# A change to a kernel

A Trainium2 kernel in raw Bass. Each change is traced through the code before it is run; then its result is given, and at the end why.

## The inputs

From the reference program:

~~~python
kernel_name = 'mk_seq_preln_d1_jaxref_r8_93c2b7'
_drawn_inputs = setup_inputs
def setup_inputs(seed: int=0):
    np.random.seed(seed)
    _w = jnp.asarray
    def _L0_attn_setup():
        import jax, jax.numpy as jnp
        import numpy as np
        B, T, D = (2, 256, 128)
        H, DH = (16, 64)
        BASE = 10000.0
        def _rotate_half(u):
            u1, u2 = (u[..., :u.shape[-1] // 2], u[..., u.shape[-1] // 2:])
            return jnp.concatenate((-u2, u1), axis=-1)
        def _rope_cos_sin(seq_len, dim, dtype):
            inv_freq = 1.0 / BASE ** (jnp.arange(0, dim, 2, dtype=jnp.float32) / dim)
            t = jnp.arange(seq_len, dtype=jnp.float32)
            freqs = jnp.einsum('i,j->ij', t, inv_freq)
            emb = jnp.concatenate((freqs, freqs), axis=-1)
            return (emb.astype(dtype), jnp.cos(emb).astype(dtype), jnp.sin(emb).astype(dtype))
        key = jax.random.key(seed)
        k1, k2, k3 = jax.random.split(key, 3)
        x = jax.random.normal(k1, (B, T, D), dtype=jnp.float32)
        qkv_w = jax.random.normal(k2, (3 * H * DH, D), dtype=jnp.float32) * np.sqrt(2.0 / (3 * H * DH))
        out_w = jax.random.normal(k3, (D, H * DH), dtype=jnp.float32) * np.sqrt(2.0 / D)
        return {'x': x, 'qkv_w': qkv_w, 'out_w': out_w}
    _L0_attn_in = _L0_attn_setup()
    def _L0_ffn_setup():
        import jax, jax.numpy as jnp
        import numpy as np
        CAPACITY_FACTOR = 1.25
        key = jax.random.key(seed)
        ks = jax.random.split(key, 6)
        B, S, H, E = (4, 512, 128, 8)
        scale = 1.0 / np.sqrt(H)
        return {'tokens': jax.random.normal(ks[0], (B, S, H), dtype=jnp.float32), 'gate_w': jax.random.normal(ks[1], (E, H), dtype=jnp.float32) * scale, 'w1': jax.random.normal(ks[2], (E, H, H), dtype=jnp.float32) * scale, 'b1': jax.random.normal(ks[3], (E, H), dtype=jnp.float32) * 0.01, 'w2': jax.random.normal(ks[4], (E, H, H), dtype=jnp.float32) * scale, 'b2': jax.random.normal(ks[5], (E, H), dtype=jnp.float32) * 0.01}
    _L0_ffn_in = _L0_ffn_setup()
    _d = {'L0_attn_x': _L0_attn_in['x'], 'L0_attn_qkv_w': _L0_attn_in['qkv_w'], 'L0_attn_out_w': _L0_attn_in['out_w'], 'L0_ffn_gate_w': _L0_ffn_in['gate_w'], 'L0_ffn_w1': _L0_ffn_in['w1'], 'L0_ffn_b1': _L0_ffn_in['b1'], 'L0_ffn_w2': _L0_ffn_in['w2'], 'L0_ffn_b2': _L0_ffn_in['b2']}
    _x0 = _d['L0_attn_x']
    _d['L0_attn_x'] = jax.random.normal(jax.random.fold_in(jax.random.key(seed), 1), (2, 1024, 128), dtype=_x0.dtype)
    del _x0
    return _d
def setup_inputs(seed=0):
    import zlib
    import numpy as np
    out = dict(_drawn_inputs(seed))
    spreads = {}
    factors = {}
    for name, (base, spread) in spreads.items():
        noise = np.random.default_rng([zlib.crc32(name.encode()), seed]).standard_normal(out[name].shape)
        drawn = base * np.exp(spread * noise) if base else spread * noise
        out[name] = jnp.asarray(drawn.astype(out[name].dtype))
    for name, factor in factors.items():
        out[name] = (out[name] * factor).astype(out[name].dtype)
    return out
~~~

## The kernel

This version passes the check below. Parts that the changes do not touch are left out, as marked.

~~~python
from contextlib import ExitStack
import concourse.bass as bass
from concourse import mybir
F32 = mybir.dt.float32
F32R = mybir.dt.float32r
BF16 = mybir.dt.bfloat16
I32 = mybir.dt.int32
ALU = mybir.AluOpType
ACT = mybir.ActivationFunctionType
AX = mybir.AxisListType
P = 128
MASKED = -3.0e38
EPS = 1e-5
UNITS = [(0, 0), (0, 1), (1, 0), (1, 1)]
KT = [4, 8, 4, 8]
# ... lines 16 to 20 left out
X_STEP = 4
J_STEP = 8
def step_order():
# ... lines 24 to 31 left out
    order = []
    for n, (u, ki) in enumerate(events):
        order.append(("T", u, ki))
        order.append(("PV", 1 if n < LAG else 0, *events[n - LAG]))
        ahead = 1 if u == 3 else 0
        if UNITS[u][1] == 1:
            if ki < 4:
                order.append(("S", ahead, (u + 1) % 4, ki))
            if ki == 7:
                order.append(("S", ahead, (u + 2) % 4, 0))
        elif ki < 3:
# ... lines 43 to 48 stand in the diff
    for item in order:
        if item[0] == "S" and item[3] < 3:
            held.append(item)
            continue
        out.append(item)
        if item[0] == "T":
            out += held
            held = []
# ... lines 57 to 62 stand in the diff
def bank_before(item, first, last):
    n, back = SHARED.index(item), 0
    while True:
        n -= 1
        if n < 0:
            if first:
# ... lines 69 to 74 left out
def attention_moe_kernel(nc, x, qkv_wT, out_wT, gate_wT, w1T, b1T, w2T, b2, cos, sin, ident_in, mask_in, lower_in, out):
    N, D = x.shape
    TILES = N // P
    B = 2
    QT = TILES // B
    E = gate_wT.shape[1]
    CAP = int(1.25 * N / E)
    PAIRS = qkv_wT.shape[1] // 384
    HEADS = 2 * PAIRS
    STEPS = 2 * PAIRS
    x_v = x.rearrange("(t p) d -> p t d", p=P)
    out_v = out.rearrange("(t p) d -> p t d", p=P)
    with ExitStack() as ctx:
        def sb(name, shape, dt=F32):
            return ctx.enter_context(nc.sbuf_tensor(name, shape, dt))
        def ps(name, shape, dt=F32):
            return ctx.enter_context(nc.psum_tensor(name, shape, dt))
        def sem(name):
            return ctx.enter_context(nc.semaphore(name))
        y = sb("y", [P, TILES, D])
        w_qkv = sb("w_qkv", [P, PAIRS * 384])
        w_out = sb("w_out", [P, HEADS, D])
        w_gate = sb("w_gate", [P, E])
        cos_s = sb("cos_s", [P, QT, 64])
        sin_s = sb("sin_s", [P, QT, 64])
        ident = sb("ident", [P, P])
        mask_f = sb("mask_f", [P, P])
        mask = sb("mask", [P, P], BF16)
        ident_b = sb("ident_b", [P, P], BF16)
        lower = sb("lower", [P, E, E])
        ones = sb("ones", [P, P])
# ... lines 106 to 112 stand in the diff
        xnT = sb("xnT", [P, N])
        qkv = sb("qkv", [P, QT, 384])
        roped = sb("roped", [P, QT, 256])
        rope_sin = sb("rope_sin", [P, 4, 256])
        qk_pair = sb("qk_pair", [P, 2, 2, 2, 512], F32R)
        q_st = sb("q_st", [P, 2, 2, 1024], F32R)
        k_st = sb("k_st", [P, 2, 2, 2, 1024], F32R)
        v_st = sb("v_st", [P, 2, QT, 2, P], F32R)
        p0 = sb("p0", [P, 1280])
        p1 = sb("p1", [P, 3328])
        pt_hi0 = sb("pt_hi0", [P, 1408], F32R)
        pt_lo0 = sb("pt_lo0", [P, 1408], F32R)
        pt_hi1 = sb("pt_hi1", [P, 3456], F32R)
        pt_lo1 = sb("pt_lo1", [P, 3456], F32R)
        neg_max = sb("neg_max", [P, S_STEP])
# ... lines 128 to 145 stand in the diff
        proj_done = sem("proj_done")
        qkv_ready = sem("qkv_ready")
        rope_part = sem("rope_part")
        rope_ready = sem("rope_ready")
        turned = sem("turned")
        qk_hi_ready = sem("qk_hi_ready")
        qk_ready = sem("qk_ready")
        spread = [sem(f"spread_half{hf}") for hf in range(2)]
# ... lines 154 to 165 left out
        y_added = sem("y_added")
        gate_done = sem("gate_done")
        gate_step = sem("gate_step")
        gate_exp = sem("gate_exp")
        gate_shift = sem("gate_shift")
        count_part = sem("count_part")
        count_done = sem("count_done")
# ... lines 173 to 177 left out
        f_e = sem("f_e")
        f_act = sem("f_act")
        f_step = sem("f_step")
        f_y = sem("f_y")
# ... lines 182 to 203 stand in the diff
        w2_s = qkv[:, 0, 128:256]
        hs = o_t[:, 0, :]
        flag = sb("flag", [P, 1], I32)
        def p_off(c, j):
            return sum((4 * c + i + 1) * P for i in range(j))
        def pt_cols(c, ki):
            start = 0
            for k in range(ki + 1):
                first = max(0, k - 4 * c)
# ... lines 213 to 223 left out
        def s_cols(u, j):
            wide = UNITS[u][1] == 1
            return s_ps[:, j % 2, :] if wide else s_ps[:, j % 2, 512 * (j // 2):512 * (j // 2) + 512]
        def at(per_step, p, b, i):
            return p * (2 * per_step) + (b * per_step + i)
        def run(eng, step):
            for b in range(B):
                step(0, b, b == 0, False)
            with eng.Fori(1, PAIRS - 1) as p:
                for b in range(B):
                    step(p, b, False, False)
            for b in range(B):
                step(PAIRS - 1, b, False, b == 1)
        def skipped(item, first, last):
# ... lines 238 to 256 stand in the diff
                    for k in range(2):
                        sp.wait_ge(qk_ready, at(X_STEP, p, b, 2 * hf + k + 1))
                        for h in range(2):
                            rows = slice(64 * h, 64 * h + 64)
                            for half in (slice(0, 64), slice(64, 128)):
                                if k:
                                    sp.dma_start(k_st[half, b, h, :, cols].bitcast(F32),
                                                 qk_pair[rows, hf, 1, :, :].bitcast(F32)).then_inc(spread[hf], 16)
# ... lines 265 to 277 left out
            with sp.If(kept):
                def load_expert(e):
# ... lines 280 to 282 left out
                    sp.dma_start(b2r, b2[bass.ds(e, 1)]).then_inc(fw_load, 16)
                load_expert(0)
                with sp.Fori(1, E) as e:
                    sp.wait_ge(f_add, e * 4)
                    load_expert(e)
                sp.wait_ge(f_add, 4 * E)
                sp.dma_start(out_v, y[:, :, :]).then_inc(stored, 16)
                sp.wait_ge(stored, 32)
# ... lines 291 to 313 stand in the diff
                                       ALU.mult).then_inc(rope_part, 1)
                    pool.wait_ge(rope_part, at(6, p, b, 3 * hf + 3))
                    pool.tensor_tensor(dst, dst, by_sin, ALU.add).then_inc(rope_ready, 1)
            def values(p, b, reused):
                v = qkv[:, :, 256:384].rearrange("p t (h d) -> p t h d", d=64)
                if reused:
                    pool.wait_ge(pv_done, at(4, p, b - 2, 4))
                dst = v_st[:, b, :, :, :]
                pool.tensor_tensor(dst[:, :, :, 0:64], v, ones[:, 0:1].unsqueeze(2).unsqueeze(3).to_broadcast(
# ... lines 323 to 346 stand in the diff
                    act.wait_ge(v_ready, at(1, p, b, 0))
                act.wait_ge(proj_done, at(J_STEP, p, b, t + 1))
                nc.scalar.activation(qkv[:, t, :], bank(("J", t))[:, 0:384], ACT.Copy).then_inc(qkv_ready, 1)
            def high(p, b, xi, first):
                hf, k = xi // 2, xi % 2
                if not first:
                    act.wait_ge(spread[hf], 16 * at(SPREADS, p, b, 0))
                act.wait_ge(turned, at(X_STEP, p, b, xi + 1))
                nc.scalar.activation(qk_pair[:, hf, k, 0, :], bank(("X", xi)), ACT.Copy,
                                     scale=1.0 if k else 0.125).then_inc(qk_hi_ready, 1)
            def exps(p, b, u, j, early):
                c = UNITS[u][1]
                w = (4 * c + j + 1) * P
                if j == 0 and not early:
                    act.wait_ge(pt_ready, at(T_STEP, p, b, [-8, 0, 4, 12][u]))
                act.wait_ge(max_ready, at(S_STEP, p, b, 4 * u + j + 1))
                o = p_off(c, j)
                nc.scalar.activation(probs[c][:, o:o + w], s_cols(u, j)[:, 0:w], ACT.Exp,
# ... lines 365 to 373 stand in the diff
                        _, u, ki = item
                        c = UNITS[u][1]
                        if ki == 0 and not (first and u < 2):
                            act.wait_ge(pv_done, at(4, p, b, u - 1))
                        act.wait_ge(pt_ready, at(T_STEP, p, b, T_OF[u] + ki + 1))
                        o, w, _, pad = pt_cols(c, ki)
                        nc.scalar.activation(pt_hi[c][:, o + pad:o + w], bank(item)[:, 0:w - pad],
                                             ACT.Copy).then_inc(pt_hi_ready, 1)
                    elif item[0] == "PV":
                        _, d, u, ki = item
                        if ki == KT[u] - 1:
                            if not (first and d == 0 and u < 2):
                                act.wait_ge(y_done, at(4, p, b - d, u - 1))
                            act.wait_ge(pv_done, at(4, p, b - d, u + 1))
                            nc.scalar.activation(o_t[:, u % 2, :], o_ps[:, :], ACT.Copy).then_inc(o_ready, 1)
                    elif item[0] == "S":
                        _, d, u, j = item
                        exps(p, b + d, u, j, first and d == 0 and u < 2)
                    elif item[0] == "J":
# ... lines 393 to 414 stand in the diff
                with act.Fori(0, E) as e:
                    act.wait_ge(fw_load, e * 64 + 64)
                    for g in range(4):
                        act.wait_ge(f_h, e * 4 + (g + 1))
                        nc.scalar.activation(z_s, o_ps[:, :], ACT.Identity, bias=b1c).then_inc(f_z, 1)
                        act.wait_ge(f_z, e * 4 + (g + 1))
                        nc.scalar.activation(e_s, z_s, ACT.Exp, scale=-1.0).then_inc(f_e, 1)
# ... lines 422 to 446 stand in the diff
                link[0] += 1
                dve.wait_ge(gate_step, link[0])
            def low(p, b, xi):
                hf, k = xi // 2, xi % 2
                dve.wait_ge(qk_hi_ready, at(X_STEP, p, b, xi + 1))
                nc.vector.scalar_tensor_tensor(out=qk_pair[:, hf, k, 1, :], in0=bank(("X", xi)),
                                               scalar=1.0 if k else 0.125, in1=qk_pair[:, hf, k, 0, :],
                                               op0=ALU.mult, op1=ALU.subtract).then_inc(qk_ready, 1)
# ... lines 455 to 459 left out
            def add_y(p, b, u, item):
                c = UNITS[u][1]
                dve.wait_ge(probs_ready, at(S_STEP, p, b, 4 * u + 4))
                nc.vector.reciprocal(inv_sum[:, u, :], row_sum[:, u, :]).then_inc(inv_ready, 1)
                dve.wait_ge(inv_ready, at(4, p, b, u + 1))
                dve.wait_ge(y_done, at(4, p, b, u + 1))
                for j in range(4):
                    rows = y[:, QT * (b % 2) + 4 * c + j, :]
                    ins = nc.vector.scalar_tensor_tensor(out=rows, in0=bank(item)[:, j * P:(j + 1) * P],
                                                         scalar=inv_sum[:, u, j:j + 1], in1=rows,
# ... lines 470 to 476 stand in the diff
                        _, u, ki = item
                        c = UNITS[u][1]
                        o, w, _, pad = pt_cols(c, ki)
                        dve.wait_ge(pt_hi_ready, at(T_STEP, p, b, T_OF[u] + ki + 1))
                        nc.vector.tensor_tensor(pt_lo[c][:, o + pad:o + w], bank(item)[:, 0:w - pad],
                                                pt_hi[c][:, o + pad:o + w], ALU.subtract).then_inc(pt_split, 1)
                    elif item[0] == "S":
                        maxes(p, b + item[1], item[2], item[3])
                    elif item[0] == "Y":
                        if not (first and item[1] == 0 and item[2] == 0):
                            dve.wait_ge(y_added, at(4, p, b - item[1], item[2]))
# ... lines 488 to 504 stand in the diff
            run(dve, step)
# ... lines 506 to 540 stand in the diff
                        dve.wait_ge(f_e, e * 4 + (g + 1))
                        nc.vector.tensor_scalar(e_s, e_s, 1.0, None, ALU.add).then_inc(f_step, 1)
                        dve.wait_ge(f_step, e * 8 + (2 * g + 1))
                        nc.vector.reciprocal(e_s, e_s).then_inc(f_step, 1)
                        dve.wait_ge(f_step, e * 8 + (2 * g + 2))
                        nc.vector.tensor_tensor(hs, z_s, e_s, ALU.mult).then_inc(f_act, 1)
                        dve.wait_ge(f_we, e + 1)
                        dve.wait_ge(f_y, e * 4 + (g + 1))
                        for j in range(4):
                            rows = y[:, 4 * g + j, :]
                            ins = nc.vector.scalar_tensor_tensor(out=rows, in0=m_ps[:, j * P:(j + 1) * P],
                                                                 scalar=we[:, 4 * g + j:4 * g + j + 1], in1=rows,
                                                                 op0=ALU.mult, op1=ALU.add)
                        ins.then_inc(f_add, 1)
                        dve.wait_ge(f_add, e * 4 + (g + 1))
# ... lines 556 to 569 stand in the diff
                elif item[0] == "J":
                    pe.wait_ge(qkv_ready, at(J_STEP, p, b, item[1] + 1))
                elif item[0] == "X":
                    pe.wait_ge(qk_ready, at(X_STEP, p, b, item[1] + 1))
                else:
                    pe.wait_ge(y_added, at(4, p, b, item[2] + 1))
# ... lines 576 to 582 stand in the diff
                taken(p, b - back + own, was)
            def project(p, b, t):
                w = w_qkv[:, bass.ds(p * 384, 384)] if b < 2 else w_qkv[:, bass.ds(p * 384 + 384, 384)]
                col = (QT * (b % 2) + t) * P
                nc.tensor.matmul(bank(("J", t))[:, 0:384], xnT[:, col:col + P], w, start=True, stop=True).then_inc(proj_done, 1)
            def turn(p, b, xi):
                hf, k = xi // 2, xi % 2
                pe.wait_ge(rope_ready, at(2, p, b, hf + 1))
                for t in range(4):
                    src = roped[:, 4 * hf + t, k * P:(k + 1) * P]
                    mm = nc.tensor.transpose(bank(("X", xi))[:, t * P:(t + 1) * P], src, ident[:, :])
                mm.then_inc(turned, 1)
            def scores(p, b, u, j, early):
# ... lines 596 to 604 left out
                for lo in range(0, width, 512):
# ... lines 606 to 609 left out
                    mm = nc.tensor.matmul(o, q, k_st[:, b % 2, h, 1, lo:hi], start=False, stop=not diag)
                mm = nc.tensor.matmul(s_cols(u, j)[:, qt * P:(qt + 1) * P], ident_b[:, :], mask[:, :],
                                      start=False, stop=True)
                mm.then_inc(scores_ready, 1)
            def values(p, b, u, ki):
                h, c = UNITS[u]
                pe.wait_ge(pt_split, at(T_STEP, p, b, T_OF[u] + ki + 1))
                o, w, first_col, _ = pt_cols(c, ki)
                v = v_st[:, b % 2, ki, h, :]
                last = ki == KT[u] - 1
                nc.tensor.matmul(o_ps[:, first_col:512], v, pt_hi[c][:, o:o + w], start=(ki == 0), stop=False)
                mm = nc.tensor.matmul(o_ps[:, first_col:512], v, pt_lo[c][:, o:o + w], start=False, stop=last)
                if last:
                    mm.then_inc(pv_done, 1)
            def output(p, b, u, item):
                h = UNITS[u][0]
                pe.wait_ge(o_ready, at(4, p, b, u + 1))
                head = p * 2 + h if b >= 0 else p * 2 + (h - 2)
                w = w_out[:, bass.ds(head, 1), :].rearrange("p a d -> p (a d)")
                for j in range(4):
                    mm = nc.tensor.matmul(bank(item)[:, j * P:(j + 1) * P], o_t[:, u % 2, j * P:(j + 1) * P], w,
# ... lines 631 to 637 stand in the diff
                        bank_free(p, b, item, first, last)
                    if item[0] == "T":
                        _, u, ki = item
                        c = UNITS[u][1]
                        if ki == 0:
                            pe.wait_ge(probs_ready, at(S_STEP, p, b, 4 * u + 4))
                        j0 = max(0, ki - 4 * c)
                        for j in range(j0, 4):
                            o = p_off(c, j) + ki * P
                            mm = nc.tensor.transpose(bank(item)[:, (j - j0) * P:(j - j0 + 1) * P],
                                                     probs[c][:, o:o + P], ident[:, :])
                        mm.then_inc(pt_ready, 1)
                    elif item[0] == "PV":
                        _, d, u, ki = item
                        if ki == 0:
                            if not (first and u == 0):
                                pe.wait_ge(o_ready, at(4, p, b, u))
                            if u == 0:
                                pe.wait_ge(v_ready, at(1, p, b, 1))
                        values(p, b - d, u, ki)
                    elif item[0] == "S":
                        scores(p, b + item[1], item[2], item[3], False)
                    elif item[0] == "J":
                        project(p, b + 1, item[1])
                    elif item[0] == "X":
# ... lines 663 to 674 stand in the diff
                        taken(0, 0, ("J", was))
                project(0, 0, t)
            taken(0, 0, ("J", QT - 1))
            for xi in range(X_STEP):
                for was in range(xi):
# ... lines 680 to 685 stand in the diff
            run(pe, step)
            for ki in range(8 - LAG, 8):
                values(PAIRS - 1, 1, 3, ki)
# ... lines 689 to 703 stand in the diff
                with pe.Fori(0, E) as e:
                    pe.wait_ge(fw_load, e * 64 + 64)
                    for g in range(4):
                        nc.tensor.matmul(o_ps[:, :], w1_s, xnT[:, 512 * g:512 * g + 512],
                                         start=True, stop=True).then_inc(f_h, 1)
                        pe.wait_ge(f_act, e * 4 + (g + 1))
                        for j in range(4):
                            o = m_ps[:, j * P:(j + 1) * P]
                            nc.tensor.matmul(o, hs[:, j * P:(j + 1) * P], w2_s, start=True, stop=False)
                            mm = nc.tensor.matmul(o, ones[0:1, :], b2r, start=False, stop=True)
# ... lines 714 to 716 left out
def kernel(L0_attn_x, L0_attn_qkv_w, L0_attn_out_w, L0_ffn_gate_w, L0_ffn_w1, L0_ffn_b1, L0_ffn_w2, L0_ffn_b2):
# ... lines 718 to 721 left out
    nb, T, D = L0_attn_x.shape
    N = nb * T
    E = L0_ffn_gate_w.shape[0]
    HD = L0_attn_out_w.shape[1]
    DH = 64
# ... lines 727 to 731 left out
    cos = np.concatenate([cosv, cosv], 1).reshape(T // 128, 128, DH).transpose(1, 0, 2)
    sin = np.concatenate([-sinv, sinv], 1).reshape(T // 128, 128, DH).transpose(1, 0, 2)
# ... lines 734 to 755 left out
~~~

## The check

Each version is built for the chip and then run in the instruction-level simulator with its race detector on. The run must end, and the outputs must be finite and agree with the reference within bounds. A version can fail by a data race, a semaphore race, a deadlock, NaN or inf, wrong values, a read of memory that it has not written, or a refusal by the build. The simulator fills memory that was never written with NaN and refuses most reads of bytes that still belong to an earlier tile.

## Change 1, to the kernel above

~~~diff
--- before.py
+++ after.py
@@ -43,6 +43,19 @@
             order.append(("S", 0, u + 1, ki + 1))
         order += extra.get((u, ki), [])
     return order
+GATE = {
+    (3, 0): [("GN", 0)], (3, 2): [("GT", 0), ("GN", 1)], (3, 3): [("GL", 0)], (3, 4): [("GT", 1), ("GS", 0)],
+    (3, 5): [("GL", 1)], (3, 6): [("GS", 1)], (3, 7): [("GN", 2)],
+}
+def with_gate(order):
+    out = []
+    for item in order:
+        if item[0] == "T" and out:
+            out += GATE.get(at_event, [])
+        if item[0] == "T":
+            at_event = item[1:]
+        out.append(item)
+    return out + GATE[at_event]
 def exp_later(order):
     out = []
     held = [("S", 0, 1, 0)]
@@ -57,6 +70,8 @@
     return out
 ORDER = step_order()
 ACT_ORDER = exp_later(ORDER)
+LAST_ORDER = with_gate(ORDER)
+LAST_ACT_ORDER = with_gate(ACT_ORDER)
 RING = 3
 SHARED = [i for i in ORDER if i[0] in ("T", "J", "X", "Y")]
 BANK = {item: n % RING for n, item in enumerate(SHARED)}
@@ -106,7 +121,6 @@
         stats = sb("stats", [P, TILES, 6])
         mean_var = sb("mean_var", [P, TILES, 2])
         ve = sb("ve", [P, TILES])
-        sd = sb("sd", [P, TILES])
         r0 = sb("r0", [P, TILES])
         r1 = sb("r1", [P, TILES])
         rstd = sb("rstd", [P, TILES])
@@ -128,18 +142,26 @@
         row_sum = sb("row_sum", [P, 4, 4])
         inv_sum = sb("inv_sum", [P, 4, 4])
         o_t = sb("o_t", [P, 2, 512])
-        xn = roped[:, :, :].rearrange("p t (a d) -> p (t a) d", a=2)
+        minus_half = sb("minus_half", [P, 1])
+        xn_at = [p1[:, 0:2048].rearrange("p (t d) -> p t d", d=D),
+                 roped[:, :, :].rearrange("p t (a d) -> p (t a) d", a=2)]
         s_ps = ps("s_ps", [P, 2, 1024])
         o_ps = ps("o_ps", [P, 512])
         ring_ps = ps("ring_ps", [P, RING, 512])
         m_ps = ring_ps[:, 0, :]
-        load_x = sem("load_x")
+        logits_ps = s_ps[:, 1, 0:TILES * E].rearrange("p (t e) -> p t e", e=E)
+        counts_ps = s_ps[:, 1, 512:512 + E]
+        load_x = [sem(f"load_x{g}") for g in range(4)]
+        load_i = sem("load_i")
+        load_t = sem("load_t")
         load_c = sem("load_c")
+        load_w0 = sem("load_w0")
         load_w = sem("load_w")
         load_o = sem("load_o")
         const_ready = sem("const_ready")
+        const_pool = sem("const_pool")
         ln_step = sem("ln_step")
-        sd_ready = sem("sd_ready")
+        root_ready = sem("root_ready")
         xn_ready = sem("xn_ready")
         xn_turned = sem("xn_turned")
         xnT_ready = sem("xnT_ready")
@@ -182,22 +204,22 @@
         f_we = sem("f_we")
         f_add = sem("f_add")
         f_end = sem("f_end")
-        lg = p0[:, 0:128].rearrange("p (t e) -> p t e", e=E)
-        ex = p0[:, 128:256].rearrange("p (t e) -> p t e", e=E)
-        pr = p0[:, 256:384].rearrange("p (t e) -> p t e", e=E)
-        sel = p0[:, 384:512].rearrange("p (t e) -> p t e", e=E)
-        wt = p0[:, 512:640].rearrange("p (t e) -> p t e", e=E)
-        g_max = p0[:, 640:656]
-        g_sum = p0[:, 656:672]
-        g_inv = p0[:, 672:688]
+        spare = qkv[:, 1:QT, :].rearrange("p t c -> p (t c)")
+        def by_tile(n):
+            return spare[:, n * TILES * E:(n + 1) * TILES * E].rearrange("p (t e) -> p t e", e=E)
+        shifted, ex, pr, sel = [by_tile(n) for n in range(4)]
+        g_max = sb("g_max", [P, TILES])
+        g_sum = sb("g_sum", [P, TILES])
+        g_inv = sb("g_inv", [P, TILES])
+        gt, eq = [spare[:, 4 * TILES * E + n * 4 * E * E:4 * TILES * E + (n + 1) * 4 * E * E].rearrange(
+            "p (t e f) -> p t e f", e=E, f=E) for n in range(2)]
         cnt = p0[:, 688:696]
         keep = p0[:, 696:704]
         any_kept = p0[:, 704:705]
         we = p0[:, 720:736]
+        wt = p0[:, 512:640].rearrange("p (t e) -> p t e", e=E)
         b1c = p0[:, 740:741]
         b2r = p0[0:1, 768:896]
-        gt = p1[:, 0:1024].rearrange("p (t e j) -> p t e j", e=E, j=E)
-        eq = p1[:, 1024:2048].rearrange("p (t e j) -> p t e j", e=E, j=E)
         z_s = p1[:, 2048:2560]
         e_s = p1[:, 2560:3072]
         w1_s = qkv[:, 0, 0:128]
@@ -238,19 +260,24 @@
             back = item[0] in ("PV", "Y") and item[1] == 1
             ahead = item[0] in ("J", "X") or (item[0] == "S" and item[1] == 1)
             return (first and back) or (last and ahead)
+        def rope_operands(hf):
+            t0 = 4 * hf
+            def by_head(a):
+                return a.rearrange("p t (s d) -> p t s d", d=64)
+            def table(tab, lo, n):
+                return tab[:, t0:t0 + 4, lo:lo + n].unsqueeze(2).to_broadcast([P, 4, 4, n])
+            return by_head(qkv[:, t0:t0 + 4, 0:256]), by_head(roped[:, t0:t0 + 4, :]), by_head(rope_sin[:, :, :]), table
         @block.sync
         def _(sp):
-            sp.dma_start(y[:, 0:QT, :], x_v[:, 0:QT, :]).then_inc(load_x, 16)
-            sp.dma_start(y[:, QT:TILES, :], x_v[:, QT:TILES, :]).then_inc(load_x, 16)
-            sp.dma_start(ident[:, :], ident_in).then_inc(load_c, 16)
-            sp.dma_start(w_qkv[:, :], qkv_wT).then_inc(load_w, 16)
-            sp.dma_start(cos_s[:, :, :], cos).then_inc(load_c, 16)
-            sp.dma_start(sin_s[:, :, :], sin).then_inc(load_c, 16)
-            sp.dma_start(mask_f[:, :], mask_in).then_inc(load_c, 16)
-            sp.dma_start(lower[:, :, :], lower_in).then_inc(load_c, 16)
+            def load_rows(g):
+                sp.dma_start(y[:, 4 * g:4 * g + 4, :], x_v[:, 4 * g:4 * g + 4, :]).then_inc(load_x[g], 16)
+            load_rows(0)
+            load_rows(1)
+            sp.dma_start(w_qkv[:, 0:384], qkv_wT[:, 0:384]).then_inc(load_w0, 16)
+            load_rows(2)
+            load_rows(3)
             sp.dma_start(w_out[0:64, :, :], out_wT).then_inc(load_o, 16)
             sp.dma_start(w_out[64:128, :, :], out_wT).then_inc(load_o, 16)
-            sp.dma_start(w_gate[:, :], gate_wT).then_inc(load_o, 16)
             def spread_step(p, b):
                 for hf in range(2):
                     cols = slice(512 * hf, 512 * hf + 512)
@@ -291,23 +318,18 @@
             sp.nop()
         @block.gpsimd
         def _(pool):
-            def rope(p, b, first):
+            def root(n):
+                pool.wait_ge(ln_step, n + 1)
+                cols = slice(4 * (n % 4), 4 * (n % 4) + 4)
+                pool.tensor_tensor(r0[:, cols], ve[:, cols], minus_half[:, 0:1].to_broadcast([P, 4]),
+                                   ALU.pow).then_inc(root_ready, 1)
+            def rope(p, b):
                 for hf in range(2):
-                    t0 = 4 * hf
-                    src = qkv[:, t0:t0 + 4, 0:256].rearrange("p t (s d) -> p t s d", d=64)
-                    dst = roped[:, t0:t0 + 4, :].rearrange("p t (s d) -> p t s d", d=64)
-                    by_sin = rope_sin[:, :, :].rearrange("p t (s d) -> p t s d", d=64)
-                    def table(tab, lo, n):
-                        return tab[:, t0:t0 + 4, lo:lo + n].unsqueeze(2).to_broadcast([P, 4, 4, n])
                     pool.wait_ge(qkv_ready, at(J_STEP, p, b, 4 * hf + 4))
-                    if first:
-                        pool.wait_ge(load_c, 16 * 5)
-                        pool.wait_ge(xn_turned, 4)
-                    else:
-                        pool.wait_ge(turned, at(X_STEP, p, b - 1, 2 * hf + 2))
+                    pool.wait_ge(turned, at(X_STEP, p, b - 1, 2 * hf + 2))
+                    src, dst, by_sin, table = rope_operands(hf)
                     pool.tensor_tensor(dst, src, table(cos_s, 0, 64), ALU.mult).then_inc(rope_part, 1)
-                    if hf or not first:
-                        pool.wait_ge(rope_ready, at(2, p, b, hf))
+                    pool.wait_ge(rope_ready, at(2, p, b, hf))
                     pool.tensor_tensor(by_sin[:, :, :, 0:32], src[:, :, :, 32:64], table(sin_s, 0, 32),
                                        ALU.mult).then_inc(rope_part, 1)
                     pool.tensor_tensor(by_sin[:, :, :, 32:64], src[:, :, :, 0:32], table(sin_s, 32, 32),
@@ -323,24 +345,37 @@
                     [P, QT, 2, 64]), ALU.mult).then_inc(v_hi_ready, 1)
                 pool.wait_ge(v_hi_ready, at(1, p, b, 1))
                 pool.tensor_tensor(dst[:, :, :, 64:128], v, dst[:, :, :, 0:64], ALU.subtract).then_inc(v_ready, 1)
+            pool.memset(minus_half[:, :], -0.5).then_inc(const_pool, 1)
+            pool.wait_ge(const_pool, 1)
+            for n in range(4):
+                root(n)
             pool.wait_ge(const_ready, 7)
-            for b in range(B):
-                rope(0, b, b == 0)
-                values(0, b, False)
+            pool.wait_ge(qkv_ready, J_STEP)
+            values(0, 0, False)
+            rope(0, 1)
+            values(0, 1, False)
             with pool.Fori(1, PAIRS) as p:
                 for b in range(B):
-                    rope(p, b, False)
+                    rope(p, b)
                     values(p, b, True)
+            for n in range(4, 8):
+                root(n)
         @block.scalar
         def _(act):
-            def deviation(n):
-                act.wait_ge(ln_step, n)
-                nc.scalar.activation(sd[:, :], ve[:, :], ACT.Sqrt).then_inc(sd_ready, 1)
-            def xn_copy(n0):
-                for g in range(4):
-                    act.wait_ge(xn_turned, n0 + g + 1)
-                    nc.scalar.activation(xnT[:, 512 * g:512 * g + 512], ring_ps[:, g % 2, :],
-                                         ACT.Copy).then_inc(xnT_ready, 1)
+            act.dma_start(ident[:, :], ident_in).then_inc(load_i, 16)
+            act.dma_start(cos_s[:, :, :], cos).then_inc(load_t, 16)
+            act.dma_start(sin_s[:, :, :], sin).then_inc(load_t, 16)
+            act.dma_start(mask_f[:, :], mask_in).then_inc(load_c, 16)
+            act.dma_start(w_qkv[:, 384:PAIRS * 384], qkv_wT[:, 384:PAIRS * 384]).then_inc(load_w, 16)
+            act.dma_start(lower[:, :, :], lower_in).then_inc(load_c, 16)
+            act.dma_start(w_gate[:, :], gate_wT).then_inc(load_o, 16)
+            def xn_copy(g, bank_of_g, again):
+                act.wait_ge(xn_turned, 4 * again + g + 1)
+                nc.scalar.activation(xnT[:, 512 * g:512 * g + 512], bank_of_g, ACT.Copy).then_inc(xnT_ready, 1)
+            def gate_exps(g):
+                act.wait_ge(gate_shift, g + 1)
+                nc.scalar.activation(ex[:, 4 * g:4 * g + 4, :], shifted[:, 4 * g:4 * g + 4, :],
+                                     ACT.Exp).then_inc(gate_exp, 1)
             def project(p, b, t, first):
                 if t == 0 and not first:
                     act.wait_ge(rope_ready, at(2, p, b, 0))
@@ -365,9 +400,7 @@
                                      bias=neg_max[:, 4 * u + j:4 * u + j + 1],
                                      accum_out=row_sum[:, u, j:j + 1]).then_inc(probs_ready, 1)
             def step(p, b, first, last):
-                start = first or (isinstance(p, int) and p == 0)
-                pend = []
-                for item in ACT_ORDER:
+                for item in LAST_ACT_ORDER if last else ACT_ORDER:
                     if skipped(item, first, last):
                         continue
                     if item[0] == "T":
@@ -393,22 +426,27 @@
                         project(p, b + 1, item[1], False)
                     elif item[0] == "X":
                         high(p, b + 1, item[1], False)
-            deviation(1)
-            xn_copy(0)
+                    elif item[0] == "GT":
+                        xn_copy(item[1], s_ps[:, 0, 0:512], True)
+                    elif item[0] == "GS":
+                        gate_exps(item[1])
+            for g in range(2):
+                xn_copy(g, ring_ps[:, g, :], False)
             for t in range(QT):
                 project(0, 0, t, True)
             for xi in range(X_STEP):
                 high(0, 0, xi, True)
+            for g in range(2, 4):
+                xn_copy(g, ring_ps[:, g - 2, :], False)
             for j in range(4):
                 exps(0, 0, 0, j, True)
             run(act, step)
             act.wait_ge(y_done, 4 * STEPS - 2)
             act.wait_ge(pv_done, 4 * STEPS)
             nc.scalar.activation(o_t[:, 1, :], o_ps[:, :], ACT.Copy).then_inc(o_ready, 1)
-            deviation(2)
-            xn_copy(4)
-            act.wait_ge(gate_shift, 1)
-            nc.scalar.activation(ex, lg, ACT.Exp).then_inc(gate_exp, 1)
+            for g in range(2, 4):
+                xn_copy(g, s_ps[:, 0, 0:512], True)
+                gate_exps(g)
             act.wait_ge(flag_ready, 1)
             kept = act.value_load(flag[0:1, 0:1], min_val=0, max_val=1)
             with act.If(kept):
@@ -422,25 +460,54 @@
             act.nop()
         @block.vector
         def _(dve):
-            def layernorm(k):
-                for t in range(TILES):
-                    nc.vector.bn_stats(stats[:, t, :], y[:, t, :]).then_inc(gate_step, 1)
-                dve.wait_ge(gate_step, link[0] + TILES)
-                for t in range(TILES):
-                    nc.vector.bn_aggr(mean_var[:, t, :], stats[:, t, :]).then_inc(gate_step, 1)
-                dve.wait_ge(gate_step, link[0] + 2 * TILES)
-                link[0] += 2 * TILES
-                nc.vector.tensor_scalar(ve[:, :], mean_var[:, :, 1], EPS, None, ALU.add).then_inc(ln_step, 1)
-                dve.wait_ge(sd_ready, k)
-                after(nc.vector.reciprocal(r0[:, :], sd[:, :]))
-                after(nc.vector.tensor_tensor(r1[:, :], r0[:, :], r0[:, :], ALU.mult))
-                after(nc.vector.tensor_tensor(r1[:, :], r1[:, :], ve[:, :], ALU.mult))
-                after(nc.vector.tensor_scalar(r1[:, :], r1[:, :], -0.5, 1.5, ALU.mult, ALU.add))
-                after(nc.vector.tensor_tensor(rstd[:, :], r0[:, :], r1[:, :], ALU.mult))
-                for t in range(TILES):
-                    ins = nc.vector.tensor_scalar(xn[:, t, :], y[:, t, :], mean_var[:, t, 0:1], rstd[:, t:t + 1],
-                                                  ALU.subtract, ALU.mult)
-                    ins.then_inc(xn_ready, 1)
+            def layernorm(g, again):
+                tiles = range(4 * g, 4 * g + 4)
+                cols = slice(4 * g, 4 * g + 4)
+                for t in tiles:
+                    ins = nc.vector.bn_stats(stats[:, t, :], y[:, t, :])
+                    if t < tiles[-1]:
+                        ins.then_inc(gate_step, 1)
+                        link[0] += 1
+                after(ins)
+                for t in tiles:
+                    ins = nc.vector.bn_aggr(mean_var[:, t, :], stats[:, t, :])
+                    if t < tiles[-1]:
+                        ins.then_inc(gate_step, 1)
+                        link[0] += 1
+                after(ins)
+                nc.vector.tensor_scalar(ve[:, cols], mean_var[:, cols, 1], EPS, None, ALU.add).then_inc(ln_step, 1)
+                dve.wait_ge(root_ready, 4 * again + g + 1)
+                after(nc.vector.tensor_tensor(r1[:, cols], r0[:, cols], r0[:, cols], ALU.mult))
+                after(nc.vector.tensor_tensor(r1[:, cols], r1[:, cols], ve[:, cols], ALU.mult))
+                after(nc.vector.tensor_scalar(r1[:, cols], r1[:, cols], -0.5, 1.5, ALU.mult, ALU.add))
+                after(nc.vector.tensor_tensor(rstd[:, cols], r0[:, cols], r1[:, cols], ALU.mult))
+                for t in tiles:
+                    ins = nc.vector.tensor_scalar(xn_at[again][:, t, :], y[:, t, :], mean_var[:, t, 0:1],
+                                                  rstd[:, t:t + 1], ALU.subtract, ALU.mult)
+                ins.then_inc(xn_ready, 1)
+            def choose(g):
+                cols = slice(4 * g, 4 * g + 4)
+                wide, square = [P, 4, E], [P, 4, E, E]
+                logits = logits_ps[:, cols, :]
+                dve.wait_ge(gate_done, g + 1)
+                after(nc.vector.tensor_reduce(g_max[:, cols], logits, AX.X, ALU.max))
+                nc.vector.tensor_tensor(shifted[:, cols, :], logits, g_max[:, cols].unsqueeze(2).to_broadcast(wide),
+                                        ALU.subtract).then_inc(gate_shift, 1)
+                dve.wait_ge(gate_exp, g + 1)
+                after(nc.vector.tensor_reduce(g_sum[:, cols], ex[:, cols, :], AX.X, ALU.add))
+                after(nc.vector.reciprocal(g_inv[:, cols], g_sum[:, cols]))
+                after(nc.vector.tensor_tensor(pr[:, cols, :], ex[:, cols, :],
+                                              g_inv[:, cols].unsqueeze(2).to_broadcast(wide), ALU.mult))
+                other = pr[:, cols, :].unsqueeze(2).to_broadcast(square)
+                own = pr[:, cols, :].unsqueeze(3).to_broadcast(square)
+                nc.vector.tensor_tensor(gt[:, :, :, :], other, own, ALU.is_gt).then_inc(gate_step, 1)
+                link[0] += 1
+                after(nc.vector.tensor_tensor(eq[:, :, :, :], other, own, ALU.is_equal))
+                after(nc.vector.tensor_tensor(eq[:, :, :, :], eq[:, :, :, :],
+                                              lower[:, :, :].unsqueeze(1).to_broadcast(square), ALU.mult))
+                after(nc.vector.tensor_tensor(gt[:, :, :, :], gt[:, :, :, :], eq[:, :, :, :], ALU.add))
+                after(nc.vector.tensor_reduce(sel[:, cols, :], gt[:, :, :, :], AX.X, ALU.add))
+                after(nc.vector.tensor_scalar(sel[:, cols, :], sel[:, cols, :], 2.0, None, ALU.is_lt))
             link = [0]
             def after(ins):
                 ins.then_inc(gate_step, 1)
@@ -470,7 +537,7 @@
                                                          op0=ALU.mult, op1=ALU.add)
                 ins.then_inc(y_added, 1)
             def step(p, b, first, last):
-                for item in ORDER:
+                for item in LAST_ORDER if last else ORDER:
                     if skipped(item, first, last):
                         continue
                     if item[0] == "T":
@@ -488,17 +555,42 @@
                         add_y(p, b - item[1], item[2], item)
                     elif item[0] == "X":
                         low(p, b + 1, item[1])
+                    elif item[0] == "GN":
+                        dve.wait_ge(y_added, 4 * STEPS - (1 if item[1] == 2 else 4))
+                        layernorm(item[1], True)
+                    elif item[0] == "GS":
+                        choose(item[1])
+            def rope_first():
+                for hf in range(2):
+                    dve.wait_ge(qkv_ready, 4 * hf + 4)
+                    src, dst, by_sin, table = rope_operands(hf)
+                    nc.vector.tensor_tensor(dst, src, table(cos_s, 0, 64), ALU.mult).then_inc(rope_part, 1)
+                    if hf:
+                        dve.wait_ge(rope_ready, 1)
+                    nc.vector.tensor_tensor(by_sin[:, :, :, 0:32], src[:, :, :, 32:64], table(sin_s, 0, 32),
+                                            ALU.mult).then_inc(rope_part, 1)
+                    nc.vector.tensor_tensor(by_sin[:, :, :, 32:64], src[:, :, :, 0:32], table(sin_s, 32, 32),
+                                            ALU.mult).then_inc(rope_part, 1)
+                    dve.wait_ge(rope_part, 3 * hf + 3)
+                    nc.vector.tensor_tensor(dst, dst, by_sin, ALU.add).then_inc(rope_ready, 1)
+                    for k in range(2):
+                        low(0, 0, 2 * hf + k)
             nc.vector.memset(ones[:, :], 1.0).then_inc(const_ready, 1)
             for t in (pt_hi0, pt_lo0, pt_hi1, pt_lo1):
                 n = t.shape[1]
                 nc.vector.memset(t[:, n - 256:n - 128].bitcast(F32), 0.0).then_inc(const_ready, 1)
-            dve.wait_ge(load_c, 16 * 5)
+            for g in range(2):
+                dve.wait_ge(load_x[g], 16)
+                layernorm(g, False)
+            dve.wait_ge(load_i, 16)
+            nc.vector.tensor_copy(ident_b[:, :], ident[:, :]).then_inc(const_ready, 1)
+            dve.wait_ge(load_c, 32)
             nc.vector.tensor_copy(mask[:, :], mask_f[:, :]).then_inc(const_ready, 1)
-            nc.vector.tensor_copy(ident_b[:, :], ident[:, :]).then_inc(const_ready, 1)
-            dve.wait_ge(load_x, 32)
-            layernorm(1)
-            for xi in range(X_STEP):
-                low(0, 0, xi)
+            dve.wait_ge(load_t, 32)
+            rope_first()
+            for g in range(2, 4):
+                dve.wait_ge(load_x[g], 16)
+                layernorm(g, False)
             for j in range(4):
                 maxes(0, 0, 0, j)
             maxes(0, 0, 1, 0)
@@ -506,35 +598,20 @@
             dve.wait_ge(y_added, 4 * STEPS - 1)
             add_y(PAIRS - 1, 1, 3, ("Y", 1, 3))
             dve.wait_ge(y_added, 4 * STEPS)
-            layernorm(2)
-            dve.wait_ge(gate_done, 1)
-            logits = m_ps[:, 0:TILES * E].rearrange("p (t e) -> p t e", e=E)
-            wide = [P, TILES, E]
-            after(nc.vector.tensor_reduce(g_max, logits, AX.X, ALU.max))
-            nc.vector.tensor_tensor(lg, logits, g_max.unsqueeze(2).to_broadcast(wide), ALU.subtract).then_inc(gate_shift, 1)
-            dve.wait_ge(gate_exp, 1)
-            after(nc.vector.tensor_reduce(g_sum, ex, AX.X, ALU.add))
-            after(nc.vector.reciprocal(g_inv, g_sum))
-            after(nc.vector.tensor_tensor(pr, ex, g_inv.unsqueeze(2).to_broadcast(wide), ALU.mult))
-            other = pr.unsqueeze(2).to_broadcast([P, TILES, E, E])
-            own = pr.unsqueeze(3).to_broadcast([P, TILES, E, E])
-            nc.vector.tensor_tensor(gt, other, own, ALU.is_gt).then_inc(gate_step, 1)
-            link[0] += 1
-            after(nc.vector.tensor_tensor(eq, other, own, ALU.is_equal))
-            after(nc.vector.tensor_tensor(eq, eq, lower[:, :, :].unsqueeze(1).to_broadcast([P, TILES, E, E]), ALU.mult))
-            after(nc.vector.tensor_tensor(gt, gt, eq, ALU.add))
-            after(nc.vector.tensor_reduce(sel, gt, AX.X, ALU.add))
-            after(nc.vector.tensor_scalar(sel, sel, 2.0, None, ALU.is_lt))
-            nc.vector.tensor_reduce(cnt, sel.rearrange("p t e -> p e t"), AX.X, ALU.add).then_inc(count_part, 1)
+            layernorm(3, True)
+            choose(2)
+            choose(3)
+            nc.vector.tensor_reduce(cnt, sel[:, :, :].rearrange("p t e -> p e t"), AX.X, ALU.add).then_inc(count_part, 1)
             dve.wait_ge(count_done, 1)
-            after(nc.vector.tensor_scalar(keep, m_ps[:, 256:256 + E], float(CAP), None, ALU.is_le))
+            after(nc.vector.tensor_scalar(keep, counts_ps, float(CAP), None, ALU.is_le))
             after(nc.vector.tensor_reduce(any_kept, keep, AX.X, ALU.max))
             nc.vector.tensor_copy(flag[:, :], any_kept).then_inc(flag_ready, 1)
             dve.wait_ge(flag_ready, 1)
             kept = dve.value_load(flag[0:1, 0:1], min_val=0, max_val=1)
             with dve.If(kept):
-                after(nc.vector.tensor_tensor(sel, sel, keep.unsqueeze(1).to_broadcast(wide), ALU.mult))
-                after(nc.vector.tensor_tensor(wt, pr, sel, ALU.mult))
+                after(nc.vector.tensor_tensor(sel[:, :, :], sel[:, :, :], keep.unsqueeze(1).to_broadcast([P, TILES, E]),
+                                              ALU.mult))
+                after(nc.vector.tensor_tensor(wt, pr[:, :, :], sel[:, :, :], ALU.mult))
                 with dve.Fori(0, E) as e:
                     nc.vector.tensor_copy(we.unsqueeze(2), wt[:, :, bass.ds(e, 1)]).then_inc(f_we, 1)
                     for g in range(4):
@@ -556,14 +633,23 @@
             dve.nop()
         @block.tensor
         def _(pe):
-            def turn_xn(n0):
-                for g in range(4):
-                    pe.wait_ge(xn_ready, n0 + 4 * g + 4)
-                    if g >= 2:
-                        pe.wait_ge(xnT_ready, n0 // 4 + g - 1)
-                    for t in range(4):
-                        mm = nc.tensor.transpose(ring_ps[:, g % 2, t * P:(t + 1) * P], xn[:, 4 * g + t, :], ident[:, :])
-                    mm.then_inc(xn_turned, 1)
+            def turn_xn(g, bank_of_g, again):
+                pe.wait_ge(xn_ready, 4 * again + g + 1)
+                for t in range(4):
+                    mm = nc.tensor.transpose(bank_of_g[:, t * P:(t + 1) * P], xn_at[again][:, 4 * g + t, :], ident[:, :])
+                mm.then_inc(xn_turned, 1)
+            def turn_again(g):
+                if g:
+                    pe.wait_ge(xnT_ready, 4 + g)
+                turn_xn(g, s_ps[:, 0, 0:512], True)
+            def gate_logits(g):
+                if g:
+                    pe.wait_ge(gate_shift, g)
+                pe.wait_ge(xnT_ready, 4 + g + 1)
+                for t in range(4 * g, 4 * g + 4):
+                    mm = nc.tensor.matmul(logits_ps[:, t, :], xnT[:, t * P:(t + 1) * P], w_gate[:, :],
+                                          start=True, stop=True)
+                mm.then_inc(gate_done, 1)
             def taken(p, b, item):
                 if item[0] == "T":
                     pe.wait_ge(pt_split, at(T_STEP, p, b, T_OF[item[1]] + item[2] + 1))
@@ -576,7 +662,7 @@
             def bank_free(p, b, item, first, last):
                 before = bank_before(item, first, last)
                 if before is None:
-                    pe.wait_ge(qk_ready, X_STEP)
+                    pe.wait_ge(xnT_ready, 4)
                     return
                 was, back = before
                 own = {"T": 0, "J": 1, "X": 1, "Y": -was[1] if was[0] == "Y" else 0}[was[0]]
@@ -631,7 +717,7 @@
                                           start=True, stop=True)
                 mm.then_inc(y_done, 1)
             def step(p, b, first, last):
-                for item in ORDER:
+                for item in LAST_ORDER if last else ORDER:
                     if skipped(item, first, last):
                         continue
                     if item[0] in ("T", "J", "X", "Y"):
@@ -663,12 +749,15 @@
                         turn(p, b + 1, item[1])
                     elif item[0] == "Y":
                         output(p, b - item[1], item[2], item)
-            pe.wait_ge(load_c, 16 * 5)
-            turn_xn(0)
-            pe.wait_ge(xnT_ready, 4)
-            pe.wait_ge(load_w, 16)
-            pe.wait_ge(load_o, 48)
-            pe.wait_ge(const_ready, 7)
+                    elif item[0] == "GT":
+                        turn_again(item[1])
+                    elif item[0] == "GL":
+                        gate_logits(item[1])
+            pe.wait_ge(load_i, 16)
+            for g in range(2):
+                turn_xn(g, ring_ps[:, g, :], False)
+            pe.wait_ge(xnT_ready, 2)
+            pe.wait_ge(load_w0, 16)
             for t in range(QT):
                 for was in range(t):
                     if BANK["J", was] == BANK["J", t]:
@@ -680,6 +769,12 @@
                     if BANK["X", was] == BANK["X", xi]:
                         taken(0, 0, ("X", was))
                 turn(0, 0, xi)
+            taken(0, 0, ("X", X_STEP - 1))
+            for g in range(2, 4):
+                turn_xn(g, ring_ps[:, g - 2, :], False)
+            pe.wait_ge(load_w, 16)
+            pe.wait_ge(load_o, 48)
+            pe.wait_ge(const_ready, 7)
             for j in range(4):
                 scores(0, 0, 0, j, True)
             scores(0, 0, 1, 0, False)
@@ -689,15 +784,12 @@
             pe.wait_ge(y_added, 4 * STEPS - 1)
             pe.wait_ge(pt_split, T_STEP * STEPS)
             output(PAIRS - 1, 1, 3, ("Y", 1, 3))
-            pe.wait_ge(y_added, 4 * STEPS)
-            turn_xn(TILES)
-            pe.wait_ge(xnT_ready, 8)
-            for t in range(TILES):
-                mm = nc.tensor.matmul(m_ps[:, t * E:(t + 1) * E], xnT[:, t * P:(t + 1) * P], w_gate[:, :],
-                                      start=True, stop=True)
-            mm.then_inc(gate_done, 1)
+            turn_again(2)
+            gate_logits(2)
+            turn_again(3)
+            gate_logits(3)
             pe.wait_ge(count_part, 1)
-            nc.tensor.matmul(m_ps[:, 256:256 + E], ones[:, :], cnt, start=True, stop=True).then_inc(count_done, 1)
+            nc.tensor.matmul(counts_ps, ones[:, :], cnt, start=True, stop=True).then_inc(count_done, 1)
             pe.wait_ge(flag_ready, 1)
             kept = pe.value_load(flag[0:1, 0:1], min_val=0, max_val=1)
             with pe.If(kept):
~~~

### Trace

1. Hunks in order.
- `GATE`, `with_gate`, `LAST_ORDER`, `LAST_ACT_ORDER`: GN/GT/GL/GS items in the last step.
- `sd` out, `minus_half` in; `xn_at[0]` on `p1`, `xn_at[1]` on `roped`; `logits_ps`, `counts_ps` in `s_ps[:,1]`; load semaphores split; `root_ready`, `const_pool`.
- Gate buffers move into `qkv[:,1:QT]`; `g_max/g_sum/g_inv` get tensors.
- `rope_operands` shared; SP loads x in four groups.
- Pool: `root` by `ALU.pow`; first rope leaves; new prologue.
- ACT: constant DMAs, per-group `xn_copy`, `gate_exps`.
- DVE: per-group `layernorm`, `choose`, `rope_first`.
- PE: `turn_xn`, `turn_again`, `gate_logits`, `bank_free` fallback, reordered prologue and tail.

2. Counts. TILES=16, QT=8, PAIRS=8, STEPS=16. `load_c` gets mask and lower: 32, waited at the full 32. `load_t` 32, `load_o` 16+16+16=48, `const_ready` 1+4+2=7. `ln_step`, `root_ready`, `xn_ready`, `xn_turned`, `xnT_ready` each reach 8; layernorm order is 0,1,2,3 then again 0,1,2,3, matching `root(n)` columns `n % 4`. All totals agree with their waits.

3. Prologue, `xn_at[0]` in `p1`. DVE writes it; PE reads after `xn_ready`. The next writer of `p1` is ACT `exps` for unit 1, which follows ACT's `xn_copy(3)` waiting `xn_turned` 4. The overwrite therefore comes after the transposes.

4. Prologue banks. `turn_xn(0,1)` into ring 0,1, then `xnT_ready` 2 before `project`. `project(0,0,t)` reads xnT columns 0..1023, exactly groups 0,1. Before `turn_xn(2,3)` PE waits `taken(("X",3))` = `qk_ready` 4, so all four X results are drained; `taken(("J",7))` drained the J banks. Later users of ring 0 and 1: the first wait `xnT_ready` 4 via the fallback; PE holds that value thereafter. Whether the first shared item takes the fallback lies in the left-out part of `bank_before`. If it does, `project(0,1,t)` reading groups 2,3 is covered too.

5. `rope_first` on DVE and hand-over to Pool. DVE posts `rope_part` 6, `rope_ready` 2. Pool `rope(0,1)` hf=0 waits `qkv_ready` 12, `turned` 2, then `rope_ready` at(2,0,1,0)=2 before writing `by_sin`. Its first write, `dst` = roped[0:4], was last written by DVE at `rope_ready` 1, read by PE up to `turned` 2: chained. Can Pool's `rope_part` increment mix with DVE's wait for 6? Pool needs `qkv_ready` 12, from ACT `project(0,1,3)`, behind `project(0,1,0)` waiting `rope_ready` 2, posted after DVE's wait. The mixing is excluded, and the same chain carries `load_t` to Pool. `values(0,0)` waits `qkv_ready` 8; ACT's overwrite waits `v_ready` 1.

6. `ALU.pow` on GpSimd with a step-0 broadcast. Operands are SBUF fp32, legal for Pool; `minus_half` is written and waited by `const_pool`. Whether `tensor_tensor` accepts pow on this engine, the Trainium skill does not say; this stays open as a build risk. The Newton step refines r0. Reuse of `r0[:,cols]` in round two: `root(4)` waits `ln_step` 5, posted after DVE's waited `rstd` step of round one.

7. Placement of gate items. `with_gate` emits GATE[(3,k)] just before the next T. Last step, unit 3: after T(3,0) comes GN0; after T(3,2) GT0, GN1; T(3,3) GL0; T(3,4) GT1, GS0; T(3,5) GL1; T(3,6) GS1; T(3,7) GN2.

8. GN0 waits `y_added` 60: all adds through step 14 (b=0). Tiles 0..7 belong to b=0, final at 60; the final Y of step 14 (d=1) runs early in step 15. GN2 waits 63: tiles 8..11 are c=0 of b=1, units 0 and 2, increments 61 and 63. It needs ("Y",0,2) placed before the end of the step; the old tail waited 63 right after `run`, so it is inside the step. GN0 writes `roped` tiles (roped[0:2]): last read by PE `turn(7,1,xi)` in step 14. DVE ran `low(7,1,3)` after `qk_hi_ready` 64, which followed `turned` 64. The write after read is chained.

9. GT0 writes `s_ps[:,0,0:512]`. The last readers are ACT `exps(7,1,3,0)` and `exps(7,1,3,2)` and DVE maxes. PE at T(3,0) waited `probs_ready` at(16,7,1,16)=256, all exps done, each after `max_ready`. Ahead scores (d=1) are skipped in the last step. In unit 3, `S` items all carry ahead=1, so none remain. The bank is free. GT1 waits `xnT_ready` 5, the ACT copy of GT0. Tail: `turn_again(2)` waits 6, `turn_again(3)` waits 7.

10. ACT `xn_copy(g,again)` overwrites xnT columns read by `project`. Columns 0..1023 last read in step 13, columns 1024.. in step 14; ACT waited `proj_done` for each. Reads by `gate_logits(g)` wait `xnT_ready` 5+g. Ordered.

11. Bank of `logits_ps` (s_ps[:,1,0:512], one bank). GL(g) writes columns 32g..32g+31; DVE reads in `choose(g-1)`: reduce, then subtract posting `gate_shift` g. GL(g) waits `gate_shift` g, and `choose(g)` waits `gate_done` g+1. No two engines meet on the bank. `start=True` clears bits only, earlier logits keep their data. `counts_ps` is the next bank, written after `count_part`.

12. Deadlock check, middle. PE GT0 (after T(3,2)) needs `xn_ready` 5, from DVE GN0 after its T(3,0) split; GN0 needs Pool `root(4)`, and Pool's loop ended with `values(7,1)` needing `pv_done` at(4,7,-1,4)=56, long met. DVE GS0 needs `gate_done` 1 (PE after T(3,3)) and `gate_exp` 1 (ACT after T(3,4), GT1 first: `xn_turned` 6 needs GN1, earlier on DVE). PE T(3,5) bank wait needs `pt_split` of earlier items, before GS0 on DVE. GL1 waits `gate_shift` 1, posted inside GS0 with no later PE need. Tail: ACT `xn_copy(2)`, `gate_exps(2)`, `xn_copy(3)`; DVE `layernorm(3)` then `choose(2)`; PE `turn_again(3)` needs `xn_ready` 8, posted before `choose(2)`. No cycle.

13. Gate buffers in `qkv[:,1:8]`: 512+512 = 1024 of 2688 columns. `shifted` is written by DVE GS0 over bytes Pool read in `rope(7,1)`, `pr` and part of `gt` over bytes it read in `values(7,1)`. Chain: `v_ready` 16 → PE at PV(0,0) → `gate_done` → DVE; rope via `rope_ready` → `turned` → `low`. Closed. `ex` by ACT follows `gate_shift`. `gt` reuse: `choose(g+1)` writes after the waited `sel` reduce. `g_max` read by subtract after `after`. `cnt`, `keep`, `wt` in `p0`: last read by PE T(2,·), DVE waited later `pt_hi_ready`. `w1_s` in qkv[:,0] does not overlap.

14. Removed PE wait `y_added` 64. Later ring 0 writes (`m_ps`) follow `count_part`, which follows DVE's `y_added` 64 wait. The second store, inside `sp.If(kept)`, and the `o_ps` reuse follow `flag_ready`. `lower` was waited at `load_c` 32, `w_gate` at `load_o` 48. `link` is bound before any call, and gate items arise only outside `Fori`, so its count is static.

15. Weighing. No printed line shows a certain fault. The riskiest new access is the transpose into `s_ps[:,0,0:512]`, closed by `pe.wait_ge(probs_ready, at(S_STEP, p, b, 4 * u + 4))`; next is ring reuse after `turn_xn(2,3)`, resting on `pe.wait_ge(xnT_ready, 4)`. Remaining risk is a build refusal of pow on Pool. The forecast is a pass.

Verdict before the run: it passes the check (chance of passing: 66 in 100).

### Result

The version passed the check.

## Why change 1 passed

A near version failed with a data race:

~~~text
PsumBankConflict: PSUM bank conflict (core 0): PE WRITE(s_ps) and the earlier DVE READ(s_ps) both use PSUM bank 2, partitions 0-31, and nothing orders them: the earlier instruction is DVE instruction #1134 and engine PE is only synchronized with DVE instructions through #1127.
Prior Instruction I-2558 : DVE TensorReduce wait:S[gate_done]>=1 out=[dt.float32@g_max_set:[[16, 128], [1, 4]]] in=[dt.float32@s_ps_set+1024:[[2048, 128], [8, 4], [1, 8]]] op=AluOpType.max axis=AxisListType.X  update:S[gate_step]++1
[cut]
~~~

From that version to this one:

~~~diff
--- before.py
+++ after.py
@@ -644,4 +644,6 @@
                 turn_xn(g, s_ps[:, 0, 0:512], True)
             def gate_logits(g):
+                if g:
+                    pe.wait_ge(gate_shift, g)
                 pe.wait_ge(xnT_ready, 4 + g + 1)
                 for t in range(4 * g, 4 * g + 4):
~~~

The version holds because TensorE and VectorE take turns on the logits bank. `logits_ps = s_ps[:, 1, 0:TILES * E]` starts at column 1024 of `s_ps` and is 128 fp32 wide, so all four gate groups (32 columns each) lie in one bank, the third of `s_ps`, which agrees with the message's bank 2 and `s_ps_set+1024`. The Trainium skill, page "PSUM — Partial Sum Buffer", states the deciding rule: two engines on one bank and quadrant collide even at disjoint columns, so the guard goes by bank.

`choose(g)` reads the bank twice, the max reduce and then the subtract that posts `gate_shift`. `pe.wait_ge(gate_shift, g)` in `gate_logits` holds group g's matmuls until both reads of group g-1 are complete, and `dve.wait_ge(gate_done, g + 1)` orders the other direction.

The near version lacks that wait. Its message names the reduce waiting `gate_done>=1` into `g_max`, which is `choose(0)` reading columns 0..31. The message is cut before it names the PE write; in the printed code the next PE write to that bank is `gate_logits(1)`, on columns 32..63. Its remaining wait, `xnT_ready` 6, chains back through `xn_turned` and `xn_ready` to DVE's `layernorm(1, True)`, which comes before `choose(0)`. By the message, all of PE's waits together reach DVE instruction #1127, short of the reduce at #1134. On a chip such an overlap would, by that page, raise `PSUM_COLLISION` and corrupt reads (not run). The simulator pass says nothing of the chip.

The trace in hindsight. Step 11 decided it: one bank for all logits, closed by `gate_shift` g and `gate_done` g+1, the very wait whose absence failed the near version. Step 15 ranked other accesses as riskiest and omitted this one.

The pass settles step 6's doubt: the build accepts `ALU.pow` on Pool; chip accuracy is not run. It also settles step 4, which rested on the left-out part of `bank_before`. Steps 8 and 9 rested on left-out lines of `step_order`: the place of the Y items, and no unskipped S item following in unit 3. Step 13's `p0` chain likewise assumed the left-out `probs` mapping.

To carry over. When a change splits one PSUM result into column groups that TensorE writes while another engine reads earlier groups, work out which bank each group falls in. Groups sharing a bank need a wait in both directions, disjoint columns notwithstanding.
